# A change to a kernel

A Trainium2 kernel in raw Bass. Each change is traced through the code before it is run; then its result is given, and at the end why.

## The inputs

From the reference program:

~~~python
kernel_name = 'mk_hybrid_d2_jaxref_r8_632e92'
~~~

The reference program's inputs, by name, type and shape:

~~~text
L0_attn_a_X: float32 [2, 1024, 256]
L0_attn_a_Wq: float32 [256, 512]
L0_attn_a_Wk: float32 [256, 256]
L0_attn_a_Wv: float32 [256, 256]
L0_attn_a_Wo: float32 [512, 256]
L0_attn_b_Wq: float32 [256, 256]
L0_attn_b_Wk: float32 [256, 64]
L0_attn_b_Wv: float32 [256, 64]
L0_attn_b_Wproj: float32 [256, 256]
L0_ffn_W1: float32 [512, 256]
L0_ffn_b1: float32 [512]
L0_ffn_W2: float32 [512, 512]
L0_ffn_b2: float32 [512]
L0_ffn_W3: float32 [256, 512]
L0_ffn_b3: float32 [256]
L1_attn_a_Wq: float32 [256, 512]
L1_attn_a_Wk: float32 [256, 128]
L1_attn_a_Wv: float32 [256, 64]
L1_attn_a_Wo: float32 [256, 256]
L1_attn_a_lq1: float32 [16, 16]
L1_attn_a_lq2: float32 [16, 16]
L1_attn_a_lk1: float32 [16, 16]
L1_attn_a_lk2: float32 [16, 16]
L1_attn_a_rms_w: float32 [16]
L1_attn_b_Wq: float32 [256, 256]
L1_attn_b_Wk: float32 [256, 256]
L1_attn_b_Wv: float32 [256, 256]
L1_attn_b_Wo: float32 [256, 256]
L1_attn_b_Wbeta: float32 [256, 16]
L1_attn_b_ln_w: float32 [16, 16]
L1_attn_b_ln_b: float32 [16, 16]
L1_attn_b_Wg1: float32 [256, 16]
L1_attn_b_Wg2: float32 [16, 256]
L1_attn_b_norm_w: float32 [256]
L1_ffn_gate_W_packed: int32 [2048, 128]
L1_ffn_gate_scales: float32 [2048, 8]
L1_ffn_up_W_packed: int32 [2048, 128]
L1_ffn_up_scales: float32 [2048, 8]
L1_ffn_down_W_packed: int32 [256, 1024]
L1_ffn_down_scales: float32 [256, 64]
~~~

## The kernel

This version passes the check below. Parts that the changes do not touch are left out, as marked.

~~~python
from contextlib import ExitStack
import concourse.bass as bass
import numpy as np
from concourse import mybir
F32 = mybir.dt.float32
BF16 = mybir.dt.bfloat16
F8 = mybir.dt.float8e4
F32R = mybir.dt.float32r
I32 = mybir.dt.int32
ALU = mybir.AluOpType
ACT = mybir.ActivationFunctionType
AX = mybir.AxisListType
ds = bass.ds
P = 128
B, T, C = 2, 1024, 256
TOK = B * T
TILES = TOK // P
BT = T // P
KC = C // P
QB = 512
# ... lines 21 to 24 left out
    def sem(self, name):
        s = self.nc.alloc_semaphore(name=f"{self.tag}_{name}")
        self.sems.append(s)
        return s
    def sb(self, name, shape, dt=F32):
        return self.stack.enter_context(self.nc.sbuf_tensor(f"{self.tag}_{name}", shape, dt))
# ... lines 31 to 35 left out
    ph = Phase(nc, "init")
# ... lines 37 to 63 left out
def norm_transpose(nc, m, tag, interleave=False, loads=None, high=None, low=None, pool_work=None):
    ph = Phase(nc, tag)
# ... lines 66 to 73 left out
    scaled_d, scaled_a, turned = ph.sem("scaled_d"), ph.sem("scaled_a"), ph.sem("turned")
# ... lines 75 to 77 left out
    with nc.Block() as block:
# ... lines 79 to 87 left out
        def _(dve):
# ... lines 89 to 94 left out
            def scale(q):
# ... lines 96 to 120 left out
        def _(act):
# ... lines 122 to 126 left out
            for q in range(NQ):
# ... lines 128 to 130 left out
                for t in (4 * q + 2, 4 * q + 3):
                    act.activation(xn[:, t, :], m.x[:, t, :], ACT.Identity, bias=shift[:, t:t + 1],
                                   scale=rstd[:, t:t + 1]).then_inc(scaled_a, 1)
# ... lines 134 to 143 left out
        def _(pe):
            for q in range(NQ):
                for c in range(KC):
                    for t in range(4):
# ... lines 148 to 151 left out
                        src = xn[:, 4 * q + t, c::2] if interleave else xn[:, 4 * q + t, c * P:(c + 1) * P]
# ... lines 153 to 155 left out
def project_rope(nc, m, tag, w_d, tiles, wv_d, kv, hd, vpad, cos_d, sin_d, scr, v_sb, two=False):
    ph = Phase(nc, tag)
# ... lines 158 to 174 left out
    product, turned, summed = ph.sem("product"), ph.sem("turned"), ph.sem("summed")
# ... lines 176 to 179 left out
    with nc.Block() as block:
# ... lines 181 to 208 left out
        def _(dve):
# ... lines 210 to 215 left out
            def add(n):
# ... lines 217 to 279 left out
HG = 4
GB = 16 // HG
def pipelined(e, ops, per, iters, lead=8):
    def slot(i, s, end):
        for lag, fn in ops:
            if 0 <= s - lag < end:
                fn(i, s - lag)
    assert max(lag for lag, _ in ops) < lead <= per
    for s in range(lead):
        slot(0, s, per)
    with e.Fori(0, iters - 1) as i:
        for s in range(lead, per + lead):
            slot(i, s, per + lead)
    for s in range(lead, per + max(lag for lag, _ in ops)):
        slot(iters - 1, s, per)
def wait(e, sem, i, each, k):
    if isinstance(i, int):
        if i * each + k > 0:
            e.wait_ge(sem, i * each + k)
    else:
        assert k > 0
        e.wait_ge(sem, i * each + k)
def keep_warm(pe, m, bank, count):
    for _ in range(count):
        pe.matmul(m.ps[:, bank, :], m.ident_b[:], m.warm[:], start=True, stop=True)
def attention(nc, m, tag, scr, v_sb, wo_d, hd, kv_in_group, q_rows, scale, softcap):
    ph = Phase(nc, tag)
# ... lines 307 to 320 left out
    rz = ph.sb("rz", [P, QB])
# ... lines 322 to 338 left out
    exped, masked, weighed = ph.sem("exped"), ph.sem("masked"), ph.sem("weighed")
# ... lines 340 to 344 left out
    NS, NQ = len(steps), T // QB
    PER, ITERS = 2 * NS, B * GB // 2
# ... lines 347 to 350 left out
    ROW_BANKS = (3, 5, 6)
    n4 = lambda u, k: 4 * u + k
    lo_of = lambda qb, kt: max(kt * P - qb * QB, 0)
    def place(u):
        g, s = u // NS, u % NS
        return g, g % 2, s, *steps[s], lo_of(*steps[s])
# ... lines 357 to 362 left out
    with nc.Block() as block:
# ... lines 364 to 404 left out
        def _(pe):
            pe.wait_ge(ones_set, 3 if plain else 1)
            pe.wait_ge(wo_loaded, 16)
            def row_piece(k):
                def run(i, u):
                    g, par, s, *_ = place(u)
                    n = 4 * s + k
                    h, t, key, keys, c = piece(n)
                    if n == 0:
                        pe.wait_ge(row_staged[par], i * (12 * 16) + (g // 2 + 1) * 12 * 16)
                    bank = ROW_BANKS[n4(u, k) % 3]
                    wait(pe, row_max, i, 4 * PER, n4(u, k) - 2)
                    last = pe.matmul(m.ps[:, bank, 0:keys], q_row[:, par, h, t * P:(t + 1) * P],
                                     k_row[:, par, key:key + keys], start=True, stop=True)
                    if c != 0:
                        last = pe.matmul(m.ps[:, bank, keys - P:keys], m.ident_b[:], m.later_k[:],
                                         start=False, stop=True, skip_group_check=True)
                    last.then_inc(row_scores, 1)
                return run
            def turn_maxima(i, u):
                g, par, s, *_ = place(u)
                if s == NS - 1:
                    wait(pe, max_step, i, 2 * SPLIT, g * SPLIT + 1)
                    wait(pe, o_added, i, 4 * NQ, 2 * (g - 1) * NQ + 2)
                    pe.transpose(m.ps[0:HG * BT, 7, 0:P], nm[:, par].rearrange("p h t -> p (h t)"), m.ident[:]).then_inc(max_turned, 1)
            def scores(p):
                def run(i, u):
                    g, par, s, qb, kt, lo = place(u)
                    if s == 0 and p == 0:
                        pe.wait_ge(staged[par], i * (16 * N_DMA) + (g // 2 + 1) * 16 * N_DMA)
                        if plain:
                            pe.wait_ge(max_staged, i * 96 + (g + 1) * 48)
                    if not plain:
                        wait(pe, s_read[p], i, PER, u)
                    for h in (2 * p, 2 * p + 1):
                        bank = n4(u, h) % 3 if plain else h
                        if plain:
                            wait(pe, s_read[0], i, 4 * PER, n4(u, h) - 2)
                        last = pe.matmul(m.ps[:, bank, lo:QB], k_st[:, par, h // share, kt * P:(kt + 1) * P],
                                         q_st[:, par, h, qb * QB + lo:(qb + 1) * QB], start=True, stop=True)
                        if plain:
                            last.then_inc(s_ready[0], 1)
                    if not plain:
                        last.then_inc(s_ready[p], 1)
                return run
            def weigh(i, u):
# ... lines 451 to 453 left out
                else:
                    wait(pe, exped, i, PER, u + 1)
                if kt * P >= qb * QB:
                    wait(pe, masked, i, 2 * BT, g * BT + kt + 1)
# ... lines 458 to 480 left out
            def project(half):
                def run(i, u):
                    g, par, s, qb, *_ = place(u)
                    if s not in ends:
                        return
                    bank = 7 if plain else 6 + half
                    wait(pe, y_scaled, i, 2 * NQ, g * NQ + qb + 1)
                    wait(pe, o_added, i, 4 * NQ, 2 * (g * NQ + qb) + half - (0 if plain else 1))
                    j = (i % 2) * 2 + g if isinstance(i, int) else (i + g // 2) % 2 * 2 + par
                    w = wo[:, j % GB, :] if isinstance(i, int) else wo[:, ds(j, 1), :].rearrange("p o c -> p (o c)")
                    for t in range(2):
                        q = (2 * half + t) * P
                        last = pe.matmul(m.ps[:, bank, t * C:(t + 1) * C], y[:, q:q + P], w, start=True, stop=True)
                    last.then_inc(o_ready, 1)
# ... lines 495 to 503 left out
        def _(act):
            def from_scores(i, u):
# ... lines 506 to 509 left out
                if plain:
                    for h in range(HG):
                        wait(act, s_ready[0], i, 4 * PER, n4(u, h) + 1)
                        act.activation(e[:, u % ER, h, lo:QB], m.ps[:, n4(u, h) % 3, lo:QB], ACT.Exp,
                                       scale=scale).then_inc(s_read[0], 1)
                    return
                for p in range(2):
                    wait(act, s_ready[p], i, PER, u + 1)
                    act.activation(e[:, u % ER, 2 * p:2 * p + 2, lo:QB], m.ps[:, 2 * p:2 * p + 2, lo:QB], ACT.Tanh,
                                   scale=scale / softcap).then_inc(s_read[p], 1)
            def exponential(i, u):
# ... lines 521 to 523 left out
                act.activation(tile, tile, ACT.Exp, scale=softcap).then_inc(exped, 1)
            def copy_raw(i, u):
                g, par, s, qb, *_ = place(u)
                if s in ends:
                    wait(act, weighed, i, PER, u + 1)
                    wait(act, y_scaled, i, 2 * NQ, g * NQ + qb)
                    act.copy(y_raw[:], m.ps[:, 4, :]).then_inc(raw_copied, 1)
# ... lines 531 to 535 left out
        def _(pool):
# ... lines 537 to 553 left out
            else:
                pool.memset(ones[:], 1.0).then_inc(ones_set, 1)
                def mask(i, u):
                    g, par, s, qb, kt, lo = place(u)
                    if kt * P >= qb * QB:
                        wait(pool, exped, i, PER, u + 1)
# ... lines 560 to 564 left out
        def _(dve):
            def maxima(i, u):
                g, par, s, *_ = place(u)
                for k in range(4):
                    h, t, key, keys, c = piece(4 * s + k)
                    if 4 * s + k == 0:
                        wait(dve, max_turned, i, 2, g - 1)
                    wait(dve, row_scores, i, 4 * PER, 4 * u + k + 1)
                    dst = nm[:, par, h, t:t + 1] if c is None else nm_two[:, h, c, t - 4:t - 3]
                    dve.tensor_reduce(dst, m.ps[:, ROW_BANKS[n4(u, k) % 3], 0:keys], AX.X, ALU.max, negate=True).then_inc(row_max, 1)
# ... lines 575 to 580 left out
            def split_maxima(i, u):
# ... lines 582 to 587 left out
                dve.tensor_copy(nmT[:], m.ps[0:HG * BT, 7, 0:P]).then_inc(max_step, 1)
# ... lines 589 to 596 left out
            def accrue(i, u):
                g, par, s, qb, kt, lo = place(u)
                wait(dve, exped, i, PER, u + 1)
                if kt * P >= qb * QB:
                    wait(dve, masked, i, 2 * BT, g * BT + kt + 1)
# ... lines 602 to 605 left out
                else:
                    wait(dve, accrued, i, PER, u)
                    dve.tensor_tensor(total, total, tile, ALU.add).then_inc(accrued, 1)
# ... lines 609 to 619 left out
            def invert(part, parts):
                def run(i, u):
                    g, par, s, qb, *_ = place(u)
                    if s in ends:
                        n = g * NQ + qb
                        if plain:
                            wait(dve, z_spread, i, 2 * NQ, n + 1)
                        else:
                            wait(dve, z_copied, i, 2 * NQ, n + 1)
                        wait(dve, y_scaled, i, 2 * NQ, n)
                        cols = slice(part * QB // parts, (part + 1) * QB // parts)
                        dve.reciprocal(rz[:, cols], m.ps[:, 7, cols] if plain else z_raw[:, cols]).then_inc(inverse, 1)
                return run
            def normalise(parts):
                def run(i, u):
                    g, par, s, qb, *_ = place(u)
                    if s in ends:
                        n = g * NQ + qb
                        wait(dve, inverse, i, 2 * NQ * parts, (n + 1) * parts)
                        wait(dve, o_ready, i, 4 * NQ, 2 * n)
                        dve.tensor_tensor(y[:], y_raw[:], rz[:], ALU.mult).then_inc(y_scaled, 1)
                return run
            def add(half):
                def run(i, u):
                    g, par, s, qb, *_ = place(u)
                    if s not in ends:
                        return
                    wait(dve, o_ready, i, 4 * NQ, 2 * (g * NQ + qb) + half + 1)
                    b = (i * 2 + g) // GB if isinstance(i, int) else (i + g // 2) // 2
                    rows_x = m.x[:, ds(b * BT + (qb * 4 + 2 * half), 2), :]
                    dve.tensor_tensor(rows_x, rows_x, m.ps[:, 7 if plain else 6 + half, :]
                                      .rearrange("p (t c) -> p t c", c=C), ALU.add).then_inc(o_added, 1)
                return run
            if plain:
                pipelined(dve, [(0, maxima), (18, invert(0, 4)), (18, invert(1, 4)), (19, invert(2, 4)), (19, invert(3, 4)),
                                (19, normalise(4)), (20, add(0)), (21, add(1)), (0, join_maxima), (2, split_maxima)],
                          PER, ITERS, lead=24)
            else:
                pipelined(dve, [(3, accrue), (3, read_y), (4, read_z), (4, invert(0, 4)), (5, invert(1, 4)), (6, invert(2, 4)),
                                (6, invert(3, 4)), (6, normalise(4)), (7, add(0)), (8, add(1))], PER, ITERS, lead=12)
# ... lines 660 to 664 left out
def wait_from(e, sem, i, each, k=0):
    assert k >= 0
    if not isinstance(i, int) or i * each + k > 0:
        e.wait_ge(sem, i * each + k)
def relu_ffn(nc, m, tag, w1_d, b1_d, w2_d, b2_d, w3_d, b3_d, fp4, chunks):
    ph = Phase(nc, tag)
# ... lines 671 to 683 left out
    def loads(sp):
# ... lines 685 to 692 left out
        sp.dma_start(scale[:], fp4["scales"][:, :, cols]).then_inc(p_loaded, 16)
    parts = [(c, odd) for c in range(len(chunks)) for odd in range(2)]
    packed = ph.sb("packed", [P, 3, len(chunks) * C], I32)
    scale = ph.sb("scale", [P, 3, len(chunks) * C])
# ... lines 697 to 709 left out
    norm_transpose(nc, m, tag + "n", loads=loads, high=x_high, low=x_low, pool_work=split_weights)
    def crack(dve, step):
# ... lines 712 to 725 left out
        else:
# ... lines 727 to 730 left out
            dve.scalar_tensor_tensor(weight[:, p % 2], value, 64.0, scale[:, :, c * C:(c + 1) * C],
                                     ALU.mult, ALU.mult).then_inc(cracked, 1)
    def keep_high(act, p):
# ... lines 734 to 736 left out
        act.copy(split[:, p % 2, 0], weight[:, p % 2]).then_inc(part_high, 1)
# ... lines 738 to 747 left out
    high1, high2, whole, lowered, added = (ph.sem("high1"), ph.sem("high2"), ph.sem("whole"),
                                       ph.sem("lowered"), ph.sem("added"))
    NB = TOK // QB
    with nc.Block() as block:
        @block.gpsimd
        def _(pool):
            pool.wait_ge(loaded, 48)
            for t in range(TILES):
                pool.tensor_tensor(m.x[:, t, :], m.x[:, t, :], b3[:], ALU.add).then_inc(b3_added, 1)
# ... lines 757 to 767 left out
        def _(pe):
# ... lines 769 to 782 left out
            def second(i):
                for o in range(HT):
                    if i > 0:
                        pe.wait_ge(added, HT * (i - 1) + o + 1)
                    for k in range(HT):
                        if o == 0:
                            pe.wait_ge(lowered, 2 * HT * i + k + 1)
# ... lines 790 to 793 left out
            def third(i):
                pe.wait_ge(lowered, 2 * HT * i + 2 * HT)
# ... lines 796 to 810 left out
        def _(act):
            act.wait_ge(loaded, 48)
            def relu(i, j, product, bias, high, highed):
                o, n = j % HT, 2 * HT * i + j
                act.wait_ge(product, HT * i + o + 1)
                act.activation(high[:, o, :], m.ps[:, j, :], ACT.Relu, bias=bias[:, o:o + 1]).then_inc(highed, 1)
                if n >= 2:
                    act.wait_ge(lowered, n - 1)
                act.activation(h[:, n % 2, :], m.ps[:, j, :], ACT.Relu, bias=bias[:, o:o + 1]).then_inc(whole, 1)
# ... lines 820 to 833 left out
        def _(dve):
            def remainder(i, j, high, low, highed):
# ... lines 836 to 838 left out
                dve.tensor_tensor(low[:, o, :], h[:, n % 2, :], high[:, o, :], ALU.subtract).then_inc(lowered, 1)
                if n >= 2:
                    crack(dve, n - 2)
            def add(i):
                for t in range(HT):
                    dve.wait_ge(p3, HT * i + t + 1)
                    row = m.x[:, HT * i + t:HT * i + t + 1, :]
                    dve.tensor_tensor(row, row, m.ps[:, 4 + t:5 + t, 0:C], ALU.add).then_inc(added, 1)
            for i in range(NB):
# ... lines 848 to 851 left out
                if i > 0:
                    add(i - 1)
# ... lines 854 to 857 left out
            add(NB - 1)
    ph.close()
MLP = 2048
def gated_ffn(nc, m, a, tag):
    ph = Phase(nc, tag)
# ... lines 863 to 871 left out
    norm_transpose(nc, m, tag + "n", interleave=True, loads=loads, high=x_high, low=x_low)
# ... lines 873 to 877 left out
    high, low, down, added = ph.sem("high"), ph.sem("low"), ph.sem("down"), ph.sem("added")
    with nc.Block() as block:
        @block.tensor
        def _(pe):
            def first(s):
# ... lines 883 to 886 left out
                for part, bank, done, free in ((0, 0, gate, gelued), (1, 2, up, gated)):
                    if s >= 2:
                        pe.wait_ge(free, s - 1)
                    for k in range(KC):
                        out, w_high, w_low = m.ps[:, bank + s % 2, :], w[:, n // 2, 0, part, k, cols], w[:, n // 2, 1, part, k, cols]
# ... lines 892 to 895 left out
            def second(s):
                i, n = steps[s]
                pe.wait_ge(low, s + 1)
# ... lines 899 to 913 left out
        def _(act):
            for s in range(len(steps)):
# ... lines 916 to 922 left out
                act.copy(it_high[:, s % 2, :], it[:, s % 2, :]).then_inc(high, 1)
        @block.vector
        def _(dve):
            def finish(i):
                dve.wait_ge(down, NT * (i + 1))
                x_block = m.x[:, 4 * i:4 * i + 4, :]
                dve.tensor_tensor(x_block, x_block, m.ps[:, 4:8, 0:C], ALU.add).then_inc(added, 1)
            for s, (i, n) in enumerate(steps):
# ... lines 931 to 934 left out
                dve.tensor_tensor(it[:, s % 2, :], ge[:, s % 2, :], m.ps[:, 2 + s % 2, :], ALU.mult).then_inc(gated, 1)
                if n == 0 and i > 0:
                    finish(i - 1)
                dve.wait_ge(gated, s + 1)
                dve.wait_ge(high, s + 1)
                if s >= 2:
                    dve.wait_ge(down, s - 1)
                dve.tensor_tensor(it_low[:, s % 2, :], it[:, s % 2, :], it_high[:, s % 2, :], ALU.subtract).then_inc(low, 1)
            finish(NB - 1)
    ph.close()
def diff_attention(nc, m, a, tag, scr, v_sb):
    ph = Phase(nc, tag)
    HD, U = 16, HG * BT
    QUADS = 2 * U // HG
    EB = 4
    PER, ITERS = 2 * U, GB
    q_st = ph.sb("q_st", [96, 2, 2 * HG, T], BF16)
    k_st = ph.sb("k_st", [96, 2, 2, T], BF16)
    v_st = ph.sb("v_st", [P, 2, BT, 32])
    lv = ph.sb("lv", [P, 4, 256])
    dots = ph.sb("dots", [P, 2, 16])
    nlam = ph.sb("nlam", [P, 16])
    nm = ph.sb("nm", [P, EB, 2])
    e = ph.sb("e", [P, EB, 2, T])
# ... lines 959 to 987 stand in the diff
        @block.sync
        def _(sp):
            for n, name in enumerate(("lq1", "lk1", "lq2", "lk2")):
                sp.dma_start(lv[:, n, :], a[name].partition_broadcast(P)).then_inc(lam_loaded, 16)
            for g in range(2 * GB):
                if g >= 2:
                    sp.wait_ge(valued, BT * (g - 1))
                j, b = g // 2, g % 2
                tok = slice(b * T, (b + 1) * T)
                for n in range(6):
                    sp.dma_start(q_st[n * HD:(n + 1) * HD, b, :, :],
                                 scr[Q_PARTS[n], j * 128:(j + 1) * 128, tok]
                                 .rearrange("(h d) t -> d h t", d=HD)).then_inc(staged[b], 16)
                    sp.dma_start(k_st[n * HD:(n + 1) * HD, b, :, :],
                                 scr[K_PARTS[n], 512 + j * 32:512 + (j + 1) * 32, tok]
                                 .rearrange("(h d) t -> d h t", d=HD)).then_inc(staged[b], 16)
                sp.dma_start(v_st[:, b, :, :], v_sb[:, b * BT:(b + 1) * BT, j, :]).then_inc(staged[b], 16)
        @block.tensor
        def _(pe):
            def score(s):
                def run(i, u):
                    b, h, t, L = place(u)
                    if u % U == 0 and s == 0:
                        pe.wait_ge(staged[b], (i + u // PER) * (16 * 13) + 16 * 13)
                    wait(pe, exped[s], i, PER, u - short_second(u))
                    for cc in range(t // 4 + 1):
                        bank = 2 * s + (u % 2 if t < 4 else cc)
                        n = min(QB, L - cc * QB)
                        last = pe.matmul(m.ps[:, bank, 0:n], q_st[:, b, 2 * h + s, t * P:(t + 1) * P],
                                         k_st[:, b, s, cc * QB:cc * QB + n], start=True, stop=True)
                    last = pe.matmul(m.ps[:, bank, n - P:n], m.ident_b[:], m.later_k[:],
                                     start=False, stop=True, skip_group_check=True)
                    last.then_inc(scored[s], 1)
# ... lines 1021 to 1034 stand in the diff
                    b, h, t, L = place(u)
# ... lines 1036 to 1043 stand in the diff
                            last = pe.matmul(m.ps[32 * hq:32 * hq + 32, 6, 0:P], v_st[:, b, kb, :],
                                             prT[:, (u - h + hq) % (2 * HG), kb * P:(kb + 1) * P],
                                             start=(kb == 0), stop=(kb == t))
                    if part == 2:
                        last.then_inc(valued, 1)
                return run
            def turn_back(i, u):
                if u % HG == HG - 1:
                    wait(pe, out_copied, i, QUADS, u // HG + 1)
                    wait(pe, scaled, i, QUADS, u // HG)
# ... lines 1054 to 1069 stand in the diff
            act.activation(dots[:], dots[:], ACT.Exp).then_inc(lam_step, 1)
            def exps(s):
                def run(i, u):
                    b, h, t, L = place(u)
                    wait(act, maxed[s], i, PER, u + 1)
                    wait(act, lowered, i, PER, u - (EB - 1))
                    src = m.ps[:, 2 * s + u % 2, 0:L] if t < 4 else \
                        m.ps[:, 2 * s:2 * s + 2, :].rearrange("p a n -> p (a n)")[:, 0:L]
                    act.activation(e[:, u % EB, s, 0:L], src, ACT.Exp, bias=nm[:, u % EB, s:s + 1],
                                   accum_out=z[:, u % EB, s:s + 1]).then_inc(exped[s], 1)
# ... lines 1080 to 1098 stand in the diff
                tile = e[:, u % EB, 0, t * P:L]
                pool.tensor_tensor(tile, tile, m.later_k[:], ALU.add).then_inc(masked, 1)
# ... lines 1101 to 1110 stand in the diff
            dve.tensor_tensor(lv[:, 0, :], lv[:, 0, :], lv[:, 1, :], ALU.mult).then_inc(lam_step, 1)
            dve.tensor_tensor(lv[:, 2, :], lv[:, 2, :], lv[:, 3, :], ALU.mult).then_inc(inv, 1)
            dve.wait_ge(lam_step, 1)
            dve.wait_ge(inv, 1)
            dve.tensor_reduce(dots[:], lv[:, 0:4:2, :].rearrange("p n (h d) -> p n h d", d=HD), AX.X,
                              ALU.add).then_inc(lam_step, 1)
            dve.wait_ge(lam_step, 3)
            dve.tensor_tensor(nlam[:], dots[:, 1, :], dots[:, 0, :], ALU.subtract).then_inc(lam_step, 1)
            dve.wait_ge(lam_step, 4)
            dve.tensor_scalar(nlam[:], nlam[:], float(0.8 - 0.6 * float(np.exp(-0.3 * 0))), None,
                              ALU.subtract).then_inc(lam_step, 1)
            dve.wait_ge(lam_step, 5)
            def maxima(s):
                def run(i, u):
                    b, h, t, L = place(u)
                    wait(dve, scored[s], i, PER, u + 1)
                    src = m.ps[:, 2 * s + u % 2, 0:L] if t < 4 else \
                        m.ps[:, 2 * s:2 * s + 2, :].rearrange("p a n -> p (a n)")[:, 0:L]
# ... lines 1129 to 1153 stand in the diff
                    return
                wait(dve, returned, i, QUADS, u // HG + 1)
                out = m.ps[:, 7, 0:P].rearrange("p (h d) -> p h d", h=HG)
                dve.reciprocal(rz2[:], out[:, :, HD]).then_inc(inv2, 1)
                wait(dve, inv2, i, QUADS, u // HG + 1)
# ... lines 1159 to 1165 stand in the diff
    ph = Phase(nc, tag)
    w = ph.sb("w", [P, KC, C])
    g = ph.sb("g", [P, C])
    sq = ph.sb("sq", [P, TILES, C])
    mu = ph.sb("mu", [P, TILES, 16])
    ms = ph.sb("ms", [P, TILES, 16])
    yT = ph.sb("yT", [P, 2, KC, QB])
    eps_t = ph.sb("eps", [P, 2])
    loaded, step, eps_set = ph.sem("loaded"), ph.sem("step"), ph.sem("eps_set")
    y_loaded = [ph.sem(f"y_loaded{q}") for q in range(4)]
    centred, squared, summed, root = ph.sem("centred"), ph.sem("squared"), ph.sem("summed"), ph.sem("root")
    gained, based, squared2, summed2 = ph.sem("gained"), ph.sem("based"), ph.sem("squared2"), ph.sem("summed2")
    root2, ready = ph.sem("root2"), ph.sem("ready")
    turned, copied, product, added = ph.sem("turned"), ph.sem("copied"), ph.sem("product"), ph.sem("added")
    NQ = TILES // 4
    y = m.y_tok
    of = lambda t, q: t[:, 4 * q:4 * q + 4]
    heads = lambda t, q: of(t, q).rearrange("p t (h d) -> p t h d", d=16)
    wide = lambda t, q: of(t, q)[:, :, :, None].to_broadcast([P, 4, 16, 16])
    def slots(ops):
        for s in range(NQ + max(lag for lag, _ in ops)):
            for lag, fn in ops:
                if 0 <= s - lag < NQ:
                    fn(s - lag)
    with nc.Block() as block:
# ... lines 1191 to 1197 left out
        def _(dve):
# ... lines 1199 to 1203 left out
            def centre(q):
                dve.wait_ge(y_loaded[q], 16)
                then(dve.tensor_reduce(of(mu, q), heads(y, q), AX.X, ALU.add))
                dve.scalar_tensor_tensor(heads(y, q), wide(mu, q), -1.0 / 16, heads(y, q),
                                         ALU.mult, ALU.add).then_inc(centred, 1)
            def variance(q):
                dve.wait_ge(squared, q + 1)
                dve.tensor_reduce(of(mu, q), heads(sq, q), AX.X, ALU.add).then_inc(summed, 1)
            def gain(q):
                dve.wait_ge(root, q + 1)
                then(dve.reciprocal(of(mu, q), of(mu, q)))
                then(dve.tensor_tensor(heads(y, q), heads(y, q), wide(mu, q), ALU.mult))
                dve.tensor_tensor(of(y, q), of(y, q), of(m.gain, q), ALU.mult).then_inc(gained, 1)
            def mean_square(q):
                dve.wait_ge(squared2, q + 1)
                dve.tensor_reduce(of(ms, q), heads(sq, q), AX.X, ALU.add).then_inc(summed2, 1)
            def scale(q):
                dve.wait_ge(root2, q + 1)
                then(dve.reciprocal(of(ms, q), of(ms, q)))
                if q == 0:
                    dve.wait_ge(loaded, 32)
                then(dve.scalar_tensor_tensor(of(sq, q), of(y, q), factor, g[:, None, :].to_broadcast([P, 4, C]),
                                              ALU.mult, ALU.mult))
                dve.tensor_tensor(heads(sq, q), heads(sq, q), wide(ms, q), ALU.mult).then_inc(ready, 1)
            def add(q):
                dve.wait_ge(product, q + 1)
                b = 4 + 2 * (q % 2)
                dve.tensor_tensor(of(m.x, q), of(m.x, q), m.ps[:, b:b + 2, :].rearrange("p a (t c) -> p (a t) c", c=C),
                                  ALU.add).then_inc(added, 1)
            dve.memset(eps_t[:, 0:1], eps).then_inc(eps_set, 1)
            if ttt is None:
                slots([(1, mean_square), (2, scale), (4, add)])
            else:
                slots([(0, centre), (1, variance), (2, gain), (4, mean_square), (5, scale), (7, add)])
        @block.gpsimd
        def _(pool):
            for q in range(NQ if ttt is not None else 0):
                pool.wait_ge(gained, q + 1)
                pool.tensor_tensor(of(y, q), of(y, q), of(m.base, q), ALU.add).then_inc(based, 1)
        @block.scalar
        def _(act):
# ... lines 1245 to 1247 left out
            def square_root(q):
                act.wait_ge(summed, q + 1)
                act.activation(of(mu, q), of(mu, q), ACT.Sqrt, scale=1.0 / 16, bias=eps_t[:, 0:1]).then_inc(root, 1)
# ... lines 1251 to 1254 left out
            def square_root2(q):
                act.wait_ge(summed2, q + 1)
                act.activation(of(ms, q), of(ms, q), ACT.Sqrt, scale=1.0 / 16, bias=eps_t[:, 0:1]).then_inc(root2, 1)
            def copy(q):
                act.wait_ge(turned, q + 1)
# ... lines 1260 to 1262 left out
                act.copy(yT[:, q % 2], m.ps[:, b:b + 2, :]).then_inc(copied, 1)
            act.wait_ge(eps_set, 1)
            if ttt is None:
                slots([(0, square2), (1, square_root2), (2, copy)])
            else:
                slots([(0, square), (1, square_root), (3, square2), (4, square_root2), (6, copy)])
        @block.tensor
        def _(pe):
            def turn(q):
                pe.wait_ge(ready, q + 1)
                if q >= 2:
                    pe.wait_ge(copied, q - 1)
                for k in range(KC):
                    for t in range(4):
                        last = pe.transpose(m.ps[:, 2 * (q % 2) + k, t * P:(t + 1) * P],
                                            sq[:, 4 * q + t, k * P:(k + 1) * P], m.ident[:])
                last.then_inc(turned, 1)
            def project(q):
                pe.wait_ge(copied, q + 1)
# ... lines 1282 to 1293 left out
NCH = T // CH
# ... lines 1295 to 1304 left out
def scan_and_ffn(nc, m, a, tag, out_d):
    ph = Phase(nc, tag)
# ... lines 1307 to 1322 left out
    var, root, inv, rate = (s4(x) for x in ("var", "root", "inv", "rate"))
# ... lines 1324 to 1382 left out
    high, low, down, finished = ph.sem("high"), ph.sem("low"), ph.sem("down"), ph.sem("finished")
# ... lines 1384 to 1397 left out
    bc = lambda x: x[:, :, None].to_broadcast([P, NG, CH])
# ... lines 1399 to 1402 left out
    wide = lambda t: t[:, :, None].to_broadcast([P, 2 * 16, CH])
# ... lines 1404 to 1410 left out
    def turned(e, o):
# ... lines 1412 to 1437 left out
    def for_block(fn):
        def run(n):
            if n % STEP == 0 and n // STEP < NBLK:
                fn(n // STEP)
        return run
    def at_block_end(fn):
        def run(n):
            if n % OCT == OCT - 1:
                fn(n // OCT)
        return run
    with nc.Block() as block:
        @block.sync
        def _(sp):
# ... lines 1451 to 1462 left out
            def store(j):
                sp.wait_ge(finished, j + 1)
                for b in range(B):
                    sp.dma_start(out_d[b, j * P:(j + 1) * P, :], m.x[:, b * BT + j, :]).then_inc(stored, 16)
# ... lines 1467 to 1518 left out
        def _(pool):
# ... lines 1520 to 1526 left out
            def remainder(odd):
                def run(n):
                    r = 2 * n + odd
                    reach(pool, high, r + 1)
                    reach(pool, down, r - 3)
                    pool.tensor_tensor(it_low[:, r % 4, :], it[:, r % 2, :], it_high[:, r % 4, :],
                                       ALU.subtract).then_inc(low, 1)
                return run
            def gain_and_base(j):
# ... lines 1536 to 1539 left out
                pool.tensor_tensor(y[:, j % 2], y[:, j % 2], base_gain[:, j % 2, 0], ALU.add).then_inc(o_gained, 1)
            def weigh(j):
                reach(pool, o_gained, 3 * j + 2)
                reach(pool, o_turned, j)
                pool.tensor_tensor(z[:].rearrange("p (b k) x -> p b k x", b=B), y[:, j % 2].rearrange("p (b k) x -> p b k x", b=B),
                                   g_row[:, None, :, :].to_broadcast([P, B, 2, P]), ALU.mult).then_inc(o_gained, 1)
            def p_targets(j):
# ... lines 1547 to 1552 left out
                pool.tensor_tensor(part, part, by_head(p_lw[:, 0:1, :].to_broadcast([P, B, C])), ALU.mult).then_inc(p_target, 1)
            def p_outputs(j):
# ... lines 1555 to 1557 left out
                pool.tensor_tensor(p_og[:, 0], p_q[:], row(1), ALU.add).then_inc(p_out, 1)
# ... lines 1559 to 1567 left out
        def _(pe):
# ... lines 1569 to 1634 left out
            def project_down(odd):
                def run(n):
                    r = 2 * n + odd
                    j, q = r // NT, r % NT
                    reach(pe, low, r + 1)
                    if q == 0:
                        reach(pe, finished, j)
                    w_high, w_low = weights(q // 2)[:, 0, 2, q % 2, :], weights(q // 2)[:, 1, 2, q % 2, :]
                    for t in range(B):
                        out, tok = m.ps[:, DOWN, t * C:(t + 1) * C], slice(t * P, (t + 1) * P)
                        pe.matmul(out, it_high[:, r % 4, tok], w_high, start=(q == 0 and t == 0), stop=False, skip_group_check=True)
                        pe.matmul(out, it_high[:, r % 4, tok], w_low, start=False, stop=False, skip_group_check=True)
                        last = pe.matmul(out, it_low[:, r % 4, tok], w_high, start=False, stop=(q == NT - 1), skip_group_check=True)
                    last.then_inc(down, 1)
# ... lines 1649 to 1686 left out
            def p_small_products(j):
# ... lines 1688 to 1690 left out
                for c in range(KC):
                    pe.matmul(m.ps[0:16, 3, 0:TB], p_wg1[:, c, :], p_xnT[:, c, :], start=(c == 0), stop=(c == KC - 1),
                              skip_group_check=True)
# ... lines 1694 to 1702 left out
            def p_gates(j):
                reach(pe, p_g1_in, j + 1)
                reach(pe, p_v_in, j + 1)
                for b in range(B):
                    last = pe.matmul(m.ps[:, 6, b * C:(b + 1) * C], p_g1T[:, b * P:(b + 1) * P], p_wg2[:], start=(b == 0), stop=True,
                                     skip_group_check=True)
# ... lines 1709 to 1734 left out
        def _(act):
            def copy(n):
                reach(act, qh_ready, n + 1)
                act.copy(tb[:, n, :, 0:CH], m.ps[:, QH, 0:NG * CH].rearrange("p (g e) -> p g e", g=NG)).then_inc(qh_copied, 1)
# ... lines 1739 to 1741 left out
            def square_root(n):
                reach(act, chain, n * LINKS + 1)
                act.activation(root[:], var[:], ACT.Sqrt, scale=1.0 / CH, bias=eps[:, 0:1]).then_inc(rooted, 1)
            def gelu(odd):
                def run(n):
                    r = 2 * n + odd
                    reach(act, gate, r + 1)
                    reach(act, gated, r - 1)
                    act.activation(ge[:, r % 2, :], m.ps[:, bank_of(r, 0), 0:TB], ACT.Gelu_apprx_tanh).then_inc(gelued, 1)
                return run
            def keep_high(odd):
                def run(n):
                    r = 2 * n + odd
                    reach(act, gated, r + 1)
                    reach(act, down, r - 3)
                    act.copy(it_high[:, r % 4, :], it[:, r % 2, :]).then_inc(high, 1)
# ... lines 1758 to 1761 left out
            def root_rows(j):
                reach(act, o_sum, 2 * j + 1)
                act.activation(mv[:, 0, :], mv[:, 0, :], ACT.Sqrt, scale=1.0 / CH, bias=eps[:, 0:1]).then_inc(o_root, 1)
# ... lines 1765 to 1767 left out
            def root_again(j):
                reach(act, o_sum, 2 * j + 2)
                act.activation(mv[:, 1, :], mv[:, 1, :], ACT.Sqrt, scale=1.0 / CH, bias=eps[:, 0:1]).then_inc(o_root, 1)
            def copy_rows(j):
                reach(act, o_turned, j + 1)
                act.copy(yT[:].rearrange("p g x -> p (g x)"), m.ps[:, MISC, :]).then_inc(o_copied, 1)
            def root_x(j):
                reach(act, n_step, 6 * j + 4)
                act.activation(rstd[:], agg[:, :, 1], ACT.Sqrt, bias=eps[:, 1:2]).then_inc(n_root, 1)
            def scale_second(j):
                reach(act, n_step, 6 * j + 6)
                act.activation(xn[:, 1, :], m.x[:, BT + j, :], ACT.Identity, bias=shift[:, 1:2],
                               scale=rstd[:, 1:2]).then_inc(n_scaled_a, 1)
            def keep_high_x(j):
                reach(act, n_turned, j + 1)
                reach(act, up, NT * (j - 1))
                act.copy(x_high[:, j % 2].rearrange("p k t -> p (k t)"), m.ps[:, MISC, :]).then_inc(x_high_in, 1)
# ... lines 1785 to 1787 left out
            def p_square_root(j):
                reach(act, p_step, 6 * j + 4)
                reach(act, p_scaled_d, j)
                act.activation(p_rstd[:], p_agg[:, :, 1], ACT.Sqrt, bias=eps[:, 1:2]).then_inc(p_root, 1)
            def p_scale_second(j):
                reach(act, p_step, 6 * j + 6)
                reach(act, p_turned, j)
                act.activation(p_xn[:, 1, :], m.x[:, BT + j, :], ACT.Identity, bias=p_shift[:, 1:2],
                               scale=p_rstd[:, 1:2]).then_inc(p_scaled_a, 1)
            def p_copy_x(j):
                reach(act, p_turned, j + 1)
                reach(act, p_v_ready, j)
                act.copy(p_xnT[:].rearrange("p k t -> p (k t)"), m.ps[:, 3, :]).then_inc(p_x_in, 1)
            def p_copy_g1(j):
                reach(act, p_small, j + 1)
                reach(act, p_gate_ready, j)
                act.copy(p_g1T[:], m.ps[0:16, 3, 0:TB]).then_inc(p_g1_in, 1)
# ... lines 1805 to 1828 left out
            def p_copy_turned(tile, bank, ready, done):
                def run(j):
                    reach(act, ready, j + 1)
                    was_kept(act, j - 2)
                    act.copy(tile[:, j % 2].rearrange("p n g c -> p g n c"),
                             m.ps[:, bank, :].rearrange("p (g n c) -> p g n c", g=NG, c=CH)).then_inc(done, 1)
# ... lines 1835 to 1859 left out
        def _(dve):
# ... lines 1861 to 1904 left out
            def mask(n):
# ... lines 1906 to 1916 left out
            def multiply(odd):
                def run(n):
                    r = 2 * n + odd
                    reach(dve, gelued, r + 1)
                    reach(dve, up, r + 1)
                    reach(dve, low, r - 1)
                    dve.tensor_tensor(it[:, r % 2, :], ge[:, r % 2, :], m.ps[:, bank_of(r, 1), 0:TB],
                                      ALU.mult).then_inc(gated, 1)
# ... lines 1925 to 2026 left out
        def sb(name, shape, dt=F32):
            return ctx.enter_context(nc.sbuf_tensor(name, shape, dt))
        m.x = sb("x", [P, TILES, C])
        m.ident = sb("ident", [P, P])
# ... lines 2031 to 2035 left out
        m.ps = ctx.enter_context(nc.psum_tensor("ps", [P, 8, 512], F32))
# ... lines 2037 to 2066 left out
def rope_tables(hd, interleaved, factor=1.0):
    inv = (1.0 / np.float32(10000.0) ** (np.arange(0, hd, 2, dtype=np.float32) / np.float32(hd))).astype(np.float32)
# ... lines 2069 to 2136 left out
~~~

## The check

Each version is built for the chip and then run in the instruction-level simulator with its race detector on. The run must end, and the outputs must be finite and agree with the reference within bounds. A version can fail by a data race, a semaphore race, a deadlock, NaN or inf, wrong values, a read of memory that it has not written, or a refusal by the build. The simulator fills memory that was never written with NaN and refuses most reads of bytes that still belong to an earlier tile.

## Change 1, to the kernel above

~~~diff
--- before.py
+++ after.py
@@ -959,29 +959,26 @@
     z = ph.sb("z", [P, EB, 2])
     rz = ph.sb("rz", [P, EB, 2])
     c = ph.sb("c", [P, EB])
-    t2 = ph.sb("t2", [P, 2, T])
-    low = ph.sb("low", [P, EB])
+    t2 = ph.sb("t2", [P, 4, T])
+    top = ph.sb("top", [P, EB])
+    minus = ph.sb("minus", [P, P], F32R)
+    top_diag = ph.sb("top_diag", [P, 4, P], F32R)
     rz2 = ph.sb("rz2", [P, HG])
-    pr = ph.sb("pr", [P, 2, T])
     prT = ph.sb("prT", [P, 2 * HG, T])
     outT = ph.sb("outT", [P, P])
     lam_loaded, lam_step = ph.sem("lam_loaded"), ph.sem("lam_step")
     staged = [ph.sem("staged0"), ph.sem("staged1")]
     two = lambda name: [ph.sem(name + "0"), ph.sem(name + "1")]
-    scored, maxed, exped, copied = two("scored"), two("maxed"), two("exped"), two("copied")
+    scored, maxed, exped = two("scored"), two("maxed"), two("exped")
     masked = ph.sem("masked")
     inv, coef, mixed, lowered = ph.sem("inv"), ph.sem("coef"), ph.sem("mixed"), ph.sem("lowered")
+    weighted_z, minus_set, top_spread = ph.sem("weighted_z"), ph.sem("minus_set"), ph.sem("top_spread")
     p_done, turned, valued = ph.sem("p_done"), ph.sem("turned"), ph.sem("valued")
     out_copied, returned = ph.sem("out_copied"), ph.sem("returned")
     inv2, scaled, mixable = ph.sem("inv2"), ph.sem("scaled"), ph.sem("mixable")
     def place(u):
         b, t, h = (u // U) % 2, (u // HG) % BT, u % HG
         return b, h, t, (t + 1) * P
-    def copier(u):
-        return 0 if (u // HG) % BT < 4 and u % 2 == 0 else 1
-    def copies(u, x):
-        return sum(copier(v) == x for v in range(u))
-    COPIES = (copies(2 * U, 0), copies(2 * U, 1))
     def short_second(u):
         return 1 if 1 <= u % U < U // 2 else 0
     with nc.Block() as block:
@@ -1021,14 +1018,22 @@
                 return run
             def turn(i, u):
                 b, h, t, L = place(u)
-                for x in range(2):
-                    wait(pe, copied[x], i, COPIES[x], copies(u - short_second(u), x))
-                keep_warm(pe, m, 4 + (u % 2 if t < 4 else 0), 2)
-                wait(pe, p_done, i, PER, u + 1)
+                wait(pe, p_done, i, PER, u - short_second(u))
+                keep_warm(pe, m, 4 + (u % 2 if t < 4 else 0), 1)
+                wait(pe, lowered, i, PER, u + 1)
                 for kb in range(t + 1):
                     bank = 4 + (u % 2 if t < 4 else kb // 4)
-                    last = pe.transpose(m.ps[:, bank, (kb % 4) * P:(kb % 4 + 1) * P],
-                                        pr[:, u % 2, kb * P:(kb + 1) * P], m.ident[:])
+                    pe.transpose(m.ps[:, bank, (kb % 4) * P:(kb % 4 + 1) * P],
+                                 t2[:, u % 4, kb * P:(kb + 1) * P], m.ident[:])
+                if u == 0 and (not isinstance(i, int) or i == 0):
+                    pe.wait_ge(minus_set, 2)
+                wait(pe, top_spread, i, PER, u + 1)
+                for cc in range(t // 4 + 1):
+                    bank = 4 + (u % 2 if t < 4 else cc)
+                    blocks = min(4, t + 1 - 4 * cc)
+                    last = pe.matmul(m.ps[:, bank, 0:blocks * P].rearrange("p (k q) -> p k q", q=P), minus[:],
+                                     top_diag[:, u % 4, None, :].to_broadcast([P, blocks, P]),
+                                     start=False, stop=True, skip_group_check=True)
                 last.then_inc(turned, 1)
             def value(part):
                 def run(i, u):
@@ -1036,8 +1041,7 @@
                     if h != HG - 1:
                         return
                     if part == 0:
-                        for x in range(2):
-                            wait(pe, copied[x], i, COPIES[x], copies(u + 1, x))
+                        wait(pe, p_done, i, PER, u + 1)
                         wait(pe, out_copied, i, QUADS, u // HG)
                     for kb in range((t + 1) * part // 3, (t + 1) * (part + 1) // 3):
                         for hq in range(HG):
@@ -1054,16 +1058,6 @@
                     pe.transpose(m.ps[:, 7, 0:P], outT[:], m.ident[:]).then_inc(returned, 1)
             pipelined(pe, [(0, score(0)), (5, turn), (0, score(1)), (6, value(0)), (7, value(1)), (8, value(2)),
                            (10, turn_back)], PER, ITERS, lead=14)
-        def copy_turned(e, x):
-            def run(i, u):
-                b, h, t, L = place(u)
-                if copier(u) != x:
-                    return
-                wait(e, turned, i, PER, u + 1)
-                wait(e, valued, i, QUADS, u // HG - 1)
-                src = m.ps[:, 4 + u % 2, 0:L] if t < 4 else m.ps[:, 4:6, :].rearrange("p a n -> p (a n)")[:, 0:L]
-                (e.copy if x else e.tensor_copy)(prT[:, u % (2 * HG), 0:L], src).then_inc(copied[x], 1)
-            return run
         @block.scalar
         def _(act):
             act.wait_ge(lam_step, 2)
@@ -1080,19 +1074,22 @@
                 return run
             def softmax(i, u):
                 b, h, t, L = place(u)
-                wait(act, lowered, i, PER, u + 1)
-                wait(act, turned, i, PER, u - 1)
-                act.activation(pr[:, u % 2, 0:L], t2[:, u % 2, 0:L], ACT.Exp, bias=low[:, u % EB:u % EB + 1],
-                               scale=-1.0).then_inc(p_done, 1)
+                wait(act, turned, i, PER, u + 1)
+                wait(act, valued, i, QUADS, u // HG - 1)
+                src = m.ps[:, 4 + u % 2, 0:L] if t < 4 else m.ps[:, 4:6, :].rearrange("p a n -> p (a n)")[:, 0:L]
+                act.activation(prT[:, u % (2 * HG), 0:L], src, ACT.Exp).then_inc(p_done, 1)
             def copy_out(i, u):
                 if u % HG == HG - 1:
                     wait(act, valued, i, QUADS, u // HG + 1)
                     wait(act, returned, i, QUADS, u // HG)
                     act.copy(outT[:], m.ps[:, 6, 0:P]).then_inc(out_copied, 1)
-            pipelined(act, [(0, exps(0)), (4, softmax), (5, copy_turned(act, 1)), (0, exps(1)), (9, copy_out)],
+            pipelined(act, [(0, exps(0)), (5, softmax), (0, exps(1)), (9, copy_out)],
                       PER, ITERS, lead=14)
         @block.gpsimd
         def _(pool):
+            pool.memset(minus[:].bitcast(F32), -1.0).then_inc(minus_set, 1)
+            pool.wait_ge(minus_set, 1)
+            pool.tensor_copy(minus[:], minus[:].bitcast(F32)).then_inc(minus_set, 1)
             def mask(i, u):
                 b, h, t, L = place(u)
                 wait(pool, exped[0], i, PER, u + 1)
@@ -1101,10 +1098,15 @@
             def scale_second(i, u):
                 b, h, t, L = place(u)
                 k = u % EB
-                wait(pool, coef, i, 2 * PER, 2 * u + 1)
+                wait(pool, coef, i, PER // 2, u // 2 + 1)
                 pool.tensor_tensor(e[:, k, 1, 0:L], e[:, k, 1, 0:L], c[:, k:k + 1].to_broadcast([P, L]),
                                    ALU.mult).then_inc(mixed, 1)
-            pipelined(pool, [(0, mask), (1, scale_second)], PER, ITERS, lead=14)
+            def spread_top(i, u):
+                wait(pool, lowered, i, PER, u + 1)
+                wait(pool, turned, i, PER, u - 3)
+                pool.tensor_tensor(top_diag[:, u % 4, :], m.ident[:], top[:, u % EB:u % EB + 1].to_broadcast([P, P]),
+                                   ALU.mult).then_inc(top_spread, 1)
+            pipelined(pool, [(4, spread_top), (0, mask), (2, scale_second)], PER, ITERS, lead=14)
         @block.vector
         def _(dve):
             dve.wait_ge(lam_loaded, 64)
@@ -1129,25 +1131,28 @@
                     dve.tensor_reduce(nm[:, u % EB, s:s + 1], src, AX.X, ALU.max, negate=True).then_inc(maxed[s], 1)
                 return run
             def coefficients(i, u):
-                hh = i * HG + (u % HG + HG * (u // PER))
-                k = u % EB
+                if u % 2 == 0:
+                    return
+                hh = i * HG + (u % HG + HG * (u // PER)) - 1
+                k = u % EB - 1
                 wait(dve, exped[0], i, PER, u + 1)
                 wait(dve, exped[1], i, PER, u + 1)
-                dve.reciprocal(rz[:, k, :], z[:, k, :]).then_inc(inv, 1)
-                wait(dve, inv, i, PER, u + 2)
-                dve.scalar_tensor_tensor(c[:, k:k + 1], rz[:, k, 1:2], nlam[:, ds(hh, 1)], z[:, k, 0:1],
-                                         ALU.mult, ALU.mult).then_inc(coef, 1)
-                dve.tensor_scalar(rz[:, k, 0:1], rz[:, k, 0:1], -1.0, None, ALU.mult).then_inc(coef, 1)
+                dve.tensor_tensor(c[:, k:k + 2], z[:, k:k + 2, 0], nlam[:, ds(hh, 2)], ALU.mult).then_inc(weighted_z, 1)
+                dve.reciprocal(rz[:, k:k + 2, :], z[:, k:k + 2, :]).then_inc(inv, 1)
+                wait(dve, weighted_z, i, PER // 2, u // 2 + 1)
+                wait(dve, inv, i, PER // 2, u // 2 + 2)
+                dve.tensor_tensor(c[:, k:k + 2], c[:, k:k + 2], rz[:, k:k + 2, 1], ALU.mult).then_inc(coef, 1)
             def mix(i, u):
                 b, h, t, L = place(u)
                 k = u % EB
-                wait(dve, coef, i, 2 * PER, 2 * u + 2)
+                wait(dve, coef, i, PER // 2, u // 2 + 1)
                 wait(dve, mixed, i, PER, u + 1)
                 wait(dve, masked, i, PER, u + 1)
-                wait(dve, p_done, i, PER, u - 1)
+                wait(dve, turned, i, PER, u - 3)
+                wait(dve, top_spread, i, PER, u - 3)
                 dve.sem_inc(mixable, 1)
-                dve.tensor_tensor_reduce(t2[:, u % 2, 0:L], e[:, k, 0, 0:L], e[:, k, 1, 0:L], rz[:, k, 0:1], 3.0e38,
-                                         ALU.add, ALU.min, low[:, k:k + 1]).then_inc(lowered, 1)
+                dve.tensor_tensor_reduce(t2[:, u % 4, 0:L], e[:, k, 0, 0:L], e[:, k, 1, 0:L], rz[:, k, 0:1], -3.0e38,
+                                         ALU.add, ALU.max, top[:, k:k + 1]).then_inc(lowered, 1)
             def result(i, u):
                 b, h, t, L = place(u)
                 if h != HG - 1:
@@ -1159,7 +1164,7 @@
                 cols = ds((i + u // PER) * (HG * HD), HG * HD)
                 dve.tensor_tensor(m.y_tok[:, b * BT + t, cols].rearrange("p (h d) -> p h d", h=HG), out[:, :, 0:HD],
                                   rz2[:, :, None].to_broadcast([P, HG, HD]), ALU.mult).then_inc(scaled, 1)
-            pipelined(dve, [(0, maxima(0)), (3, mix), (5, copy_turned(dve, 0)), (1, coefficients), (0, maxima(1)),
+            pipelined(dve, [(0, maxima(0)), (3, mix), (1, coefficients), (0, maxima(1)),
                             (11, result)], PER, ITERS, lead=14)
     ph.close()
 def norm_project(nc, m, tag, w_d, g_d, eps, factor, ttt=None):
~~~

### Trace

1. The diff, hunk by hunk.
- Buffers: `t2` goes from 2 to 4 slots. `low` becomes `top`, `pr` goes, and `minus` and `top_diag` (F32R) are new. Semaphores `copied` go; `weighted_z`, `minus_set` and `top_spread` come. SBUF grows by about 2.5 KiB per partition, and the total cannot be formed.
- `turn` (PE): transposes `t2`, not `pr`, into banks 4 and 5, then adds a matmul `minus` x `top_diag` with `start=False`.
- `value`: waits on `p_done` instead of `copied`.
- `copy_turned` is removed; `softmax` (ACT) now does Exp from PSUM into `prT`.
- Pool: sets `minus`, adds `spread_top`, and `scale_second` moves to lag 2.
- DVE: `coefficients` works on pairs; `mix` uses max and a positive `rz`; `copy_turned` leaves the list.

2. Bank reuse in `turn`. Is a bank overwritten before ACT has read it? U = HG*BT = 32.
- For u=1, `short_second` = 1 and the wait is for 0. For u=2 the wait is `p_done` >= 1, so softmax(0), the last user of bank 4, is done.
- At u=16 (t=4, both banks), `short_second` is 0 and the wait is 16. At u=32 it is 32.
- `keep_warm` stands after this wait. PE writes the one bank while ACT reads the other. This closes.

3. Slots of `t2`, `top` and `top_diag`.
- mix(4) writes `t2[0]` and waits `turned` >= 1 and `top_spread` >= 1, so turn(0) and the read of `top[0]` are complete.
- spread_top(4) writes `top_diag[:,0]` after `turned` >= 1, and that increment sits on the last matmul that reads it. PE reads slot u%4 after `top_spread` >= u+1.
- With a plain 64 per iteration, a middle u such as 40 gives the same distances. All three close.

4. Pair arithmetic in `coefficients`.
- u=1: k=0, hh=0, `weighted_z` wait 1, `inv` wait 2 (one increment precedes from the lambda product), `coef` = 1.
- u=3: k=2, hh=2, waits 2 and 3. u=63: waits 32 and 33, matching PER//2 = 32 per iteration.
- At i=3, u=63, hh = 12+(3+0)-1 = 14 for u//PER = 0, width 2, ending at 16 of `nlam`. In the loop u may be 65, with i at most 2, and the index stays inside 16.
- mix(0) and scale_second(0) wait `coef` >= 1.
- Does the pair at u=5 overwrite `c[0:2]` or `rz` too early? `exped` >= 6 implies exps(5) saw `lowered` >= 2, hence mixes 0 and 1 are done, and those had waited on `mixed`. The order holds.

5. Deadlock.
- DVE slot 2 holds coefficients(1), slot 3 mix(0). Pool slot 2 runs scale_second(0), slot 4 spread_top(0). PE slot 5 runs turn(0), and ACT slot 5 runs exps0(5) and then softmax(0).
- exps0(5) needs score0(5), which PE issues before turn(0), and `lowered` >= 2, mix(1) at DVE slot 4.
- mix(1) needs `mixed` >= 2 from Pool slot 3, behind coefficients(1) only. spread_top(0) comes before mask(4) and needs only mix(0).
- Later, turn(u) needs softmax(u-1) or older, at an earlier ACT slot; value(0) at slot u+6 needs softmax(u) at slot u+5. No cycle appears.

6. Removed waits. `value` used `copied`; `prT` is now written by softmax, which increments `p_done`, and `value` waits `p_done` >= u+1. softmax keeps `valued` >= u//HG-1 for the eight `prT` slots. For u=8 that is 1, so group 0 has been read. This closes.

7. New operands. `minus` is memset through an F32 bitcast, awaited at 1, copied as F32R, then `minus_set` = 2; PE waits 2 at u=0 of the prologue, where i is the int 0, and queue order carries it on. Pool operands are all SBUF. ACT reads PSUM and writes SBUF. The moving operand is at most [P, 4, P] = 512 columns, one bank. No refusal is seen.

8. Algebra of the added matmul. `minus`.T @ diag(top) gives -top[q] in every row, column q. Added to the transposed `t2` it yields t2 - top, and Exp gives the old value. Masked entries are large and negative and go to 0. This requires addition in every one of the `blocks*P` columns.

9. Does the `start=False` matmul add in every column? The Trainium skill's PSUM page says a first matmul clears the written-bits of the whole 2 KiB bank on the quadrants it writes, and sets only its own columns; a matmul without that flag adds where the bit is set and overwrites where it is clear.
- The printed transposes pass no flag: `pe.transpose(m.ps[:, bank, ...], t2[...], m.ident[:])`. Their default is not printed.
- They cannot be adding ones: for t >= 4 `keep_warm` writes bank 4 only, so an accumulating transpose would add onto what the unit before left in bank 5. As first matmuls they overwrite, which the earlier kernel also needed.
- Trip t=0: one transpose into columns 0:128. Its bits are set and the matmul adds. Correct.
- Trip t=1: the transpose of kb=0 sets bits 0:128. That of kb=1 clears the bank and sets 128:256. The matmul over 0:256 adds in 128:256 and overwrites 0:128 with -top.
- Trip t=3: only 384:512 is added. Trip t=7: in banks 4 and 5 only the last 128 columns each; six of eight blocks lose their scores.

10. What the lost scores do. Softmax then stores exp(-top) in place of exp(p-top) for those blocks. That is finite, so no NaN comes. Weights differ from the correct ones by the factor exp(p), with p the difference of two attention probabilities. Where p is small the error is small, so the damage depends on how peaked attention is and on bounds not printed. The bf16 split of q and k points to tight bounds. Elsewhere the kernel uses `start=(b == 0)` for two products in one bank, consistent with a bank-wide clear.

11. Weighing. Semaphore counts, slots, order and operands close. The fault of step 9 is on every schedule for each t >= 1, if the transposes carry the first flag as their use demands. The remaining doubt is that unprinted default and the size of the deviation against the bounds. The forecast is a run that ends with finite outputs and wrong weights.

Verdict before the run: it gives wrong values (chance of passing: 40 in 100).

### Result

The version produced NaN or inf.

~~~text
NonfiniteError: ad_rz2 has 1696 nonfinite elements, 20.703125%
~~~

## Trying a fix

Step 9 found the fault; step 10's claim of finite results fails. `ad_rz2` is the reciprocal of the weight sums; its 1696 nonfinite elements (20.703125%) are likely sums underflowed to zero, since `nlam` holds exponentials and `top` can be large. Each block needs its addition before the next clear.

~~~diff
--- before.py
+++ after.py
@@ -1022,16 +1022,12 @@
                 keep_warm(pe, m, 4 + (u % 2 if t < 4 else 0), 1)
                 wait(pe, lowered, i, PER, u + 1)
-                for kb in range(t + 1):
-                    bank = 4 + (u % 2 if t < 4 else kb // 4)
-                    pe.transpose(m.ps[:, bank, (kb % 4) * P:(kb % 4 + 1) * P],
-                                 t2[:, u % 4, kb * P:(kb + 1) * P], m.ident[:])
                 if u == 0 and (not isinstance(i, int) or i == 0):
                     pe.wait_ge(minus_set, 2)
                 wait(pe, top_spread, i, PER, u + 1)
-                for cc in range(t // 4 + 1):
-                    bank = 4 + (u % 2 if t < 4 else cc)
-                    blocks = min(4, t + 1 - 4 * cc)
-                    last = pe.matmul(m.ps[:, bank, 0:blocks * P].rearrange("p (k q) -> p k q", q=P), minus[:],
-                                     top_diag[:, u % 4, None, :].to_broadcast([P, blocks, P]),
+                for kb in range(t + 1):
+                    bank = 4 + (u % 2 if t < 4 else kb // 4)
+                    cols = slice((kb % 4) * P, (kb % 4 + 1) * P)
+                    pe.transpose(m.ps[:, bank, cols], t2[:, u % 4, kb * P:(kb + 1) * P], m.ident[:])
+                    last = pe.matmul(m.ps[:, bank, cols], minus[:], top_diag[:, u % 4, :],
                                      start=False, stop=True, skip_group_check=True)
                 last.then_inc(turned, 1)
~~~

Each addition follows its own transpose, while that block's written-bits are set. The next transpose clears bits but leaves finished sums, so every weight becomes exp(p - top) and the sum holds a one. Counts, slots and space stay as they were; `turned` stays on the final matmul. The risk is that the float32 transpose might not leave its bits set, or that the nonfinite values have a second source. The former is unlikely by the PSUM page. Chance of passing: 77 in 100.

The patched version passed the check.

The pass confirms that additions inside the `kb` loop mend `turn`; it does not show top or the sums, so the underflow remains likely only. The patched version was not run on a chip. It cures the fault. It gives up the bank-wide product and, with `top_spread` awaited first, the transposes' overlap with `spread_top`. Clearing each bank only once, at its first transpose, would also do: the later transposes would then find clear bits, overwrite and set them.

## Why change 1 failed

By the Trainium skill's PSUM page, a first matmul clears the written-bits of its whole 2 KiB bank but not its data, and an accumulating product adds only where the bit is set. Before the change nothing was added after the transposes, so cleared bits over intact data did no harm. A chip would be harmed too: the page measures the bank-wide clear on trn2 and finds that fp32 transposes set the bits.

The trace in hindsight. Step 9 found the cause; step 10 turned it into the wrong outcome, which step 11 repeats as its forecast. It said "That is finite, so no NaN comes" and took p as "the difference of two attention probabilities", assuming a coefficient near 1 without reading how `nlam` is made.

The printed code sets no such bound: `act.activation(dots[:], dots[:], ACT.Exp)`, then `dots[:, 1, :]` minus `dots[:, 0, :]`, feeding `c[:, k:k + 2]`. Neither sign is safe under Exp: a very negative top can overflow, a large one can underflow. Step 10 also stopped at `prT` and did not follow the weights to `dve.reciprocal(rz2[:], out[:, :, HD])`, where a zero sum gives inf.

A smaller slip is in step 5: "behind coefficients(1) only" leaves out mask(3), which stands before scale_second(1) in Pool slot 3 and waits for exps0(3). That wait closes too, since exps0(3) needs no mix.

To carry over. When an accumulating matmul is added over columns filled by several matmuls or transposes in one PSUM bank, check which of them clear the bank's bits on the quadrants they write. Then follow the wrong values through every Exp and reciprocal, with the real range of the coefficients, before calling them finite.
